# A change to a kernel

A Trainium2 kernel in raw Bass. Each change is traced through the code before it is run; then its result is given, and at the end why.

## The inputs

From the reference program:

~~~python
kernel_name = 'mk_xattn_seq_d2_seqx_r2_630cf9'
~~~

The reference program's inputs, by name, type and shape:

~~~text
x: float32 [32, 224, 512]
ctx_512: float32 [32, 750, 256]
L0_xattn_Wq: float32 [512, 512]
L0_xattn_bq: float32 [512]
L0_xattn_Wk: float32 [256, 512]
L0_xattn_bk: float32 [512]
L0_xattn_Wv: float32 [256, 512]
L0_xattn_bv: float32 [512]
L0_xattn_gamma: float32 [512]
L0_xattn_beta: float32 [512]
L1_xattn_Wq: float32 [512, 512]
L1_xattn_bq: float32 [512]
L1_xattn_Wk: float32 [256, 512]
L1_xattn_bk: float32 [512]
L1_xattn_Wv: float32 [256, 512]
L1_xattn_bv: float32 [512]
L1_xattn_gamma: float32 [512]
L1_xattn_beta: float32 [512]
~~~

## The kernel

This version passes the check below. Parts that the changes do not touch are left out, as marked.

~~~python
from contextlib import ExitStack
import concourse.bass as bass
from concourse import mybir
ALU = mybir.AluOpType
ACT = mybir.ActivationFunctionType
F32 = mybir.dt.float32
F32R = mybir.dt.float32r
LAYERS = 2
EPS = 1e-6
LOOP_TURNS = 2
LOOP_UNITS = 2 * LOOP_TURNS
R_HALF = 1
UNIT_GAP = 3
FIRST, AFTER = -2, 4
LO = 3
def make_schedule(batches):
    last = 2 * (batches - 1) + UNIT_GAP
    def exists(u):
        return 0 <= u <= last and u not in (1, last - 1)
    def count(u):
        return sum(exists(v) for v in range(max(u, -1) + 1))
    class Unit:
        def __init__(self, u, j=None):
            self.u, self.j = u, j
            self.layer = u % 2
            self.batch0 = (u - UNIT_GAP * self.layer) // 2
            self.par = u % 2
            self.par4 = u % 4
            self.slot = self.batch0 % 2
        def at(self, d):
            return Unit(self.u + d, self.j)
        @property
        def first(self):
            return self.j is None and self.batch0 == 0
        @property
        def real(self):
            return self.j is not None or exists(self.u)
        def n(self, d=0, m=1, add=0):
            if self.j is None:
                return m * count(self.u + d) + add
            return self.j * (LOOP_UNITS * m) + (m * (self.u + d) + add)
        def past(self, d):
            return self.j is not None or count(self.u + d) > 0
        def pair0(self):
            n = self.u if self.j is not None else count(self.u)
            return (n - 1) % 2
        def later(self, b):
            return self.j is not None or self.batch0 > b
        def batch(self, m=1, add=0):
            b = m * self.batch0 + add
            return b if self.j is None else self.j * (2 * m) + b
        def turns(self, m=1, add=0):
            b = m * (self.batch0 // 2 + 1) + add
            return b if self.j is None else self.j * m + b
    hi = (batches - 4) // LOOP_TURNS
    return Unit, (LO, hi, batches + AFTER, last)
def build_xattn(nc, x, ctx, weights, out):
    B, T, E = x.shape
    _, M, L = ctx.shape
    P = 128
    TP, TH = T // 2, 2
    MC = 6
    MP = M // MC
    EC, LC = E // P, L // P
    HALF = MC // 2
    SCALE = float(E) ** -0.5
    assert TP <= P and MP <= P and MP * MC == M and TH * TP == T
    Unit, (LO, HI, END, LAST) = make_schedule(B)
    PIECES, RB = 4, 32
    XC, CC = T // RB, -(-M // RB)
    CFULL, CREST = M // RB, M % RB
    PC = CC // PIECES * RB
    with ExitStack() as stack:
        def sb(name, shape, dt=F32):
            return stack.enter_context(nc.sbuf_tensor(name, shape, dt))
        def bank(name):
            return stack.enter_context(nc.psum_tensor(name, [P, 512], F32))
        def sem(name):
            return stack.enter_context(nc.semaphore(name))
# ... lines 80 to 92 left out
        ident = sb("ident", [P, P])
        ones = sb("ones", [P, 2])
        minus_half = sb("minus_half", [P, TH])
        x0 = sb("x0", [P, 2, TH, E])
        x1 = sb("x1", [P, 2, TH, E])
        y_out = sb("y_out", [P, 2, TH, E])
        raw = sb("raw", [P, 2, MC, L])
        xb = sb("xb", [P, EC, XC, RB])
# ... lines 101 to 106 left out
        qT_lo = sb("qT_lo", [P, LC, T], F32R)
        d_col = sb("d_col", [P, TH])
        d_row = sb("d_row", [P, T])
        dot_junk = sb("dot_junk", [P, E])
# ... lines 111 to 114 left out
        psum3 = sb("psum3", [P, HALF, T])
        psum_all = sb("psum_all", [P, T])
        oT_hi = sb("oT_hi", [P, LC, T], F32R)
        oT_lo = sb("oT_lo", [P, LC, T], F32R)
        y = sb("y", [P, 2, TH, E])
        z = sb("z", [P, LAYERS, TH, E])
        bn = sb("bn", [P, 2, TH, 6])
        mv = sb("mv", [P, 2, TH, 2])
        ve = sb("ve", [P, 2, TH])
        rstd = sb("rstd", [P, 2, TH])
        nmr = sb("nmr", [P, 2, TH])
        Wq_raw = y[:, :, :, :].rearrange("p a h e -> p (a h) e")
        WqT = y_out[:, :, :, :].rearrange("p a h e -> p (a h) e")
# ... lines 128 to 133 left out
        pv_bank = [bank("pv_bank0"), bank("pv_bank1")]
        r_psum = oq_bank[R_HALF][0:TP, T:T + TH]
        consts_ready = sem("consts_ready")
        cb_cleared = sem("cb_cleared")
# ... lines 138 to 159 left out
        raw_loaded = [[sem("raw_loaded00"), sem("raw_loaded01")], [sem("raw_loaded10"), sem("raw_loaded11")]]
        x_turned = sem("x_turned")
        ctx_turned = sem("ctx_turned")
        stored = [sem("stored0"), sem("stored1")]
        last_stored = sem("last_stored")
        ctxT_hi_done = sem("ctxT_hi_done")
        ctxT_lo_done = sem("ctxT_lo_done")
        xT_ready = sem("xT_ready")
        xT_hi_done = sem("xT_hi_done")
        xT_lo_done = sem("xT_lo_done")
        dot_done = sem("dot_done")
        d_ready = sem("d_ready")
        d_done = sem("d_done")
        q_ready = sem("q_ready")
        qT_hi_done = sem("qT_hi_done")
        qT_lo_done = sem("qT_lo_done")
        s_ready = sem("s_ready")
        smax_done = sem("smax_done")
        exp_done = sem("exp_done")
        rsum_done = sem("rsum_done")
        probs_done = sem("probs_done")
        psum3_done = sem("psum3_done")
        psum1_done = sem("psum1_done")
        psum_done = sem("psum_done")
        o_ready = sem("o_ready")
        oT_hi_done = sem("oT_hi_done")
        oT_lo_done = sem("oT_lo_done")
        resid_done = sem("resid_done")
        pv_ready = sem("pv_ready")
        y_done = sem("y_done")
        bn_done = sem("bn_done")
        mv_done = sem("mv_done")
        ve_done = sem("ve_done")
        rstd_done = sem("rstd_done")
        nmr_done = sem("nmr_done")
        z_done = sem("z_done")
        zg_done = sem("zg_done")
        ln_done = sem("ln_done")
        last_zg_done = sem("last_zg_done")
        last_ln_done = sem("last_ln_done")
        wait_alone = sem("wait_alone")
        block = stack.enter_context(nc.Block())
        def turns(eng, turn):
            for i in range(FIRST, LOOP_TURNS * LO):
                turn(i, None)
            with eng.Fori(LO, HI) as j:
                for s in range(LOOP_TURNS):
                    turn(s, j)
            for i in range(LOOP_TURNS * HI, END):
                turn(i, None)
        def units(i, j):
            return (lambda d: Unit(2 * (i + d), j)), (lambda d: Unit(2 * (i + d) + 1, j))
        def turned_x(g):
            return t_bank[1][:, 0:2 * T].rearrange("p (e t) -> p e t", e=2)
        def turned_ctx(g):
            return t_bank[1][:, 0:LC * PC].rearrange("p (l m) -> p l m", l=LC)
        def piece(g):
            return slice(g * PC, min((g + 1) * PC, M))
        XB_DMAS, CB_DMAS = P // RB * EC, P // RB * (LC + 1)
        PIECES_OF_PAIR = [-(-2 * (p + 1) * MP // PC) for p in range(HALF)]
        PAIRS_OF_PIECE = [(min((g + 1) * PC, M) - 1) // (2 * MP) + 1 for g in range(PIECES)]
        def x_in(u, h):
            return z[0:TP, 0, h, :] if u.layer else x0[0:TP, u.slot, h, :]
        fold_bank = [score_bank + pv_bank, pv_bank]
        @block.sync
        def _(sp):
            def load_qk(l):
                W = weights[l]
                Wq = W["Wq"].rearrange("(c p) f -> p c f", p=P)
                for half in range(2):
                    cols = slice(half * E // 2, (half + 1) * E // 2)
                    sp.dma_start(Wq_raw[:, :, cols], Wq[:, :, cols]).then_inc(q_loaded[l][half], 16)
                sp.dma_start(Wk_raw, W["Wk"].rearrange("(c p) f -> p c f", p=P)).then_inc(k_loaded[l], 16)
            def load_v(l):
                sp.dma_start(Wv_raw, weights[l]["Wv"].rearrange("(c p) e -> p c e", p=P)).then_inc(v_loaded[l], 16)
            def load_rows(l):
                W = weights[l]
                sp.dma_start(bv_row[:, l, :], W["bv"].partition_broadcast(P)).then_inc(rows_loaded[l], 16)
                sp.dma_start(gamma_row[:, l, :], W["gamma"].partition_broadcast(P)).then_inc(rows_loaded[l], 16)
                sp.dma_start(beta_row[:, l, :], W["beta"].partition_broadcast(P)).then_inc(rows_loaded[l], 16)
            def load_x(u):
                if not u.real:
                    return
                if u.past(-4):
                    sp.wait_ge(resid_done, u.n(-4, 2))
                    sp.sem_inc(wait_alone, 1)
                sp.dma_start(x0[0:TP, u.slot], x[u.batch()].rearrange("(h p) e -> p h e", h=TH)).then_inc(x_loaded[u.slot], 16)
            def load_xb(u):
                if not u.real:
                    return
                if u.past(-2):
                    sp.wait_ge(x_turned, u.batch(2))
                    sp.sem_inc(wait_alone, 1)
                blocks = x[u.batch()].rearrange("(c r) (k b s) -> b k r c s", r=RB, k=EC, s=RB)
                for b in range(P // RB):
                    for k in range(EC):
                        sp.dma_start(xb[b * RB:(b + 1) * RB, k, :, :], blocks[b, k]).then_inc(xb_loaded, 16)
            def load_cb(u):
                if not u.real:
                    return
                if u.past(-2):
                    sp.wait_ge(ctx_turned, u.batch(PIECES))
                    sp.sem_inc(wait_alone, 1)
                src = ctx[u.batch()]
                full = src[0:CFULL * RB, :].rearrange("(c r) (k b s) -> b k r c s", r=RB, k=LC, s=RB)
                rest = src[CFULL * RB:M, :].rearrange("r (k b s) -> b r k s", k=LC, s=RB)
                for b in range(P // RB):
                    for k in range(LC):
                        sp.dma_start(cb[b * RB:(b + 1) * RB, k, 0:CFULL, :], full[b, k]).then_inc(cb_loaded, 16)
                    sp.dma_start(cb[b * RB:b * RB + CREST, :, CFULL, :], rest[b]).then_inc(cb_loaded, 16)
            def load_ctx(u, l):
                if not u.real:
                    return
                if u.past(-4):
                    sp.wait_ge(o_ready, u.n(-1, 2, l - 1))
                    sp.sem_inc(wait_alone, 1)
                cols = slice(l * P, (l + 1) * P)
                src = ctx[u.batch()].rearrange("(c p) l -> p c l", c=MC)
                sp.dma_start(raw[0:MP, u.slot, :, cols], src[:, :, cols]).then_inc(raw_loaded[u.slot][l], 16)
            def store(u):
                if not u.real:
                    return
                rows = out[u.batch()].rearrange("(h p) e -> p h e", h=TH)
                if u.j is None and u.u == LAST:
                    sp.wait_ge(ln_done, u.n(m=2, add=-1))
                    sp.dma_start(rows[:, 0, :], y_out[0:TP, u.slot, 0, :]).then_inc(stored[u.slot], 16)
                    sp.wait_ge(last_ln_done, 1)
                    sp.dma_start(rows[:, 1, :], y_out[0:TP, u.slot, 1, :]).then_inc(last_stored, 16)
                    return
                sp.wait_ge(ln_done, u.n(m=2))
                sp.sem_inc(wait_alone, 1)
                sp.dma_start(rows, y_out[0:TP, u.slot]).then_inc(stored[u.slot], 16)
            start = Unit(0)
            load_qk(0)
            load_xb(start)
            sp.wait_ge(cb_cleared, 1)
            load_cb(start)
            load_x(start)
            load_ctx(start, 0)
            load_ctx(start, 1)
            load_rows(0)
            load_v(0)
            sp.wait_ge(wT_ready, 6)
            load_qk(1)
            load_xb(Unit(2))
            load_x(Unit(2))
            load_cb(Unit(2))
            sp.wait_ge(Wv_lo_done, 1)
            load_v(1)
            load_rows(1)
            def turn(i, j):
                a, b = units(i, j)
                if a(+0).later(1):
                    load_cb(a(+0))
                if a(+1).later(1):
                    load_xb(a(+1))
                if a(+1).later(1):
                    load_x(a(+1))
                if a(+0).later(0):
                    load_ctx(a(+0), 0)
                    load_ctx(a(+0), 1)
                store(b(-2))
# ... lines 322 to 324 left out
            sp.wait_ge(last_stored, 16)
        @block.tensor
        def _(pe):
            def transpose_weights(l):
                banks = fold_bank[l]
                for part in range(6):
                    if part in (0, EC // 2):
                        pe.wait_ge(q_loaded[l][part // (EC // 2)], 16)
                    elif part == EC:
                        pe.wait_ge(k_loaded[l], 16)
                    if part >= len(banks):
                        pe.wait_ge(WqT_done, EC * l + part - len(banks) + 1)
                    b = banks[part % len(banks)]
                    if part < EC:
                        for e in range(EC):
                            ins = nc.tensor.transpose(b[:, e * P:(e + 1) * P], Wq_raw[:, e, part * P:(part + 1) * P], ident[:, :])
                    else:
                        for f in range(2):
                            for c in range(LC):
                                at = f * L + c * P
                                ff = 2 * (part - EC) + f
                                ins = nc.tensor.transpose(b[:, at:at + P], Wk_raw[:, c, ff * P:(ff + 1) * P], ident[:, :])
                    ins.then_inc(wT_ready, 1)
            def fold_weights(l):
                banks = fold_bank[l]
                pe.wait_ge(WqT_done, EC * (l + 1))
                pe.wait_ge(WkT_done, 3 * (l + 1))
                if l > 0:
                    pe.wait_ge(bq_done, l)
                for e in range(EC):
                    b = banks[e % len(banks)]
                    if e >= len(banks):
                        pe.wait_ge(A_lo_done, EC * l + e - len(banks) + 1)
                    for f in range(EC):
                        ins = nc.tensor.matmul(b[:, 0:L + 1], WqT[:, f, e * P:(e + 1) * P], WkT[:, f, :],
                                               start=(f == 0), stop=(f == EC - 1))
                    ins.then_inc(A_ready, 1)
            def fold_beta():
                b = fold_bank[1][0]
                pe.wait_ge(WkT_done, 3 + 2)
                pe.wait_ge(b_loaded[1], 16 * 3)
                for f in range(EC):
                    for e in range(EC):
                        ins = nc.tensor.matmul(b[:, f:f + 1], Wq_raw[:, e, f * P:(f + 1) * P], beta_col[:, e:e + 1],
                                               start=(e == 0), stop=(e == EC - 1))
                ins.then_inc(beta_ready, 1)
            def fold_c(l):
                banks = fold_bank[l]
                pe.wait_ge(b_loaded[l], 16 * (2 + l))
                pe.wait_ge(A_lo_done, EC * l + EC - 1)
                b = banks[0]
                for c in range(LC):
                    for f in range(EC):
                        nc.tensor.matmul(b[:, c:c + 1], WkT[:, f, c * P:(c + 1) * P], bq_col[:, l, f:f + 1],
                                         start=(f == 0), stop=(f == EC - 1))
                for f in range(EC):
                    ins = nc.tensor.matmul(b[:, LC:LC + 1], bk_col[:, l, f:f + 1].to_broadcast([P, P]), bq_col[:, l, f:f + 1],
                                           start=(f == 0), stop=(f == EC - 1))
                ins.then_inc(c_ready, 1)
            def fold_w(l):
                pe.wait_ge(A_lo_done, EC * (l + 1))
                b = fold_bank[l][1]
                for e in range(EC):
                    ins = nc.tensor.transpose(b[:, e * P:(e + 1) * P], w_col[:, e:e + 1].to_broadcast([P, P]), ident[:, :])
                ins.then_inc(w_ready, 1)
            def transpose_x(u, g):
                if u.layer == 0 or not u.real:
                    return
                if g == 0:
                    pe.wait_ge(z_done, u.n(-UNIT_GAP, 2))
                if g == 0:
                    pe.wait_ge(d_done, u.n(-1))
                else:
                    pe.wait_ge(xT_lo_done, u.n(m=2, add=-1))
                b = t_bank[0]
                for e in range(2):
                    for h in range(TH):
                        at = e * T + h * TP
                        ee = 2 * g + e
                        ins = nc.tensor.transpose(b[:, at:at + TP], x_in(u, h)[:, ee * P:(ee + 1) * P],
                                                  ident[0:TP, 0:TP])
                ins.then_inc(xT_ready, 1)
            def spread_d(u):
                if not u.real:
                    return
                pe.wait_ge(dot_done, u.n(m=2))
                b = t_bank[0]
                if u.layer:
                    pe.wait_ge(xT_lo_done, u.n(m=2))
                elif u.past(-1):
                    pe.wait_ge(d_done, u.n(-1))
                for h in range(TH):
                    ins = nc.tensor.transpose(b[:, h * TP:(h + 1) * TP], d_col[0:TP, h:h + 1].to_broadcast([TP, P]),
                                              ident[0:TP, 0:TP])
                ins.then_inc(d_ready, 1)
            def q_product(u, l):
                if not u.real:
                    return
                if u.first and l == 0:
                    pe.wait_ge(A_lo_done, EC * (u.layer + 1))
                if u.past(-2):
                    pe.wait_ge(oT_lo_done, u.n(-2, 2, l - 1))
                    if l == R_HALF:
                        pe.wait_ge(resid_done, u.n(-2, 2))
                o = oq_bank[l][:, 0:T]
                for e in range(EC):
                    if l == 0 and e % 2 == 0:
                        pe.wait_ge(xT_hi_done, u.n(m=2, add=e // 2 - 1))
                    nc.tensor.matmul(o, A_hi[:, u.layer, e, l * P:(l + 1) * P], xT_hi[:, u.par, e, :], start=(e == 0), stop=False)
                    nc.tensor.matmul(o, A_lo[:, u.layer, e, l * P:(l + 1) * P], xT_hi[:, u.par, e, :], start=False, stop=False)
                for e in range(EC):
                    if l == 0 and e % 2 == 0:
                        pe.wait_ge(xT_lo_done, u.n(m=2, add=e // 2 - 1))
                    ins = nc.tensor.matmul(o, A_hi[:, u.layer, e, l * P:(l + 1) * P], xT_lo[:, u.par, e, :],
                                           start=False, stop=(e == EC - 1))
                ins.then_inc(q_ready, 1)
            def score_product(u, p):
                if not u.real:
                    return
                if u.layer == 0:
                    pe.wait_ge(ctxT_hi_done, u.batch(PIECES, PIECES_OF_PAIR[p]))
                    pe.wait_ge(ctxT_lo_done, u.batch(PIECES, PIECES_OF_PAIR[p]))
                if u.first and u.layer == 0 and p == 0:
                    pe.wait_ge(c_done, 1)
                    pe.wait_ge(w_done, 1)
                if u.past(-1) or p == 2:
                    pe.wait_ge(smax_done, u.n(m=6, add=2 * p - 8))
                b = score_bank[(u.pair0() + p) % 2]
                for c in range(2):
                    cols = slice((2 * p + c) * MP, (2 * p + c + 1) * MP)
                    o = b[0:MP, c * T:(c + 1) * T]
                    for l in range(LC):
                        if p == 0 and c == 0:
                            pe.wait_ge(qT_hi_done, u.n(m=2, add=l - 1))
                        nc.tensor.matmul(o, cT_hi[:, u.slot, l, cols], qT_hi[:, l, :], start=(l == 0), stop=False)
                        nc.tensor.matmul(o, cT_lo[:, u.slot, l, cols], qT_hi[:, l, :], start=False, stop=False)
                    for l in range(LC):
                        if p == 0 and c == 0:
                            pe.wait_ge(qT_lo_done, u.n(m=2, add=l - 1))
                        ins = nc.tensor.matmul(o, cT_hi[:, u.slot, l, cols], qT_lo[:, l, :], start=False, stop=(l == LC - 1))
                ins.then_inc(s_ready, 1)
            def o_product(u, l):
                if not u.real:
                    return
                cols = slice(l * P, (l + 1) * P)
                if u.layer == 0:
                    pe.wait_ge(raw_loaded[u.slot][l], u.turns(16))
                if u.at(1).real:
                    pe.wait_ge(qT_lo_done, u.n(1, 2, l - 1))
                elif u.past(-1):
                    pe.wait_ge(resid_done, u.n(-1, 2))
                o = oq_bank[l][:, 0:T]
                for c in range(MC):
                    if l == 0 and c % HALF == 0:
                        pe.wait_ge(probs_done, u.n(m=2, add=c // HALF - 1))
                    ins = nc.tensor.matmul(o, raw[0:MP, u.slot, c, cols], probs[0:MP, u.par4, c, :],
                                           start=(c == 0), stop=(c == MC - 1))
                if l == R_HALF:
                    pe.wait_ge(psum_done, u.n())
                    for h in range(TH):
                        ins = nc.tensor.matmul(r_psum[:, h:h + 1], psum_all[0:MP, h * TP:(h + 1) * TP], ones[0:MP, 0:1],
                                               start=True, stop=True)
                ins.then_inc(o_ready, 1)
            def pv_product(u, h):
                if not u.real:
                    return
                if u.past(-1):
                    pe.wait_ge(y_done, u.n(-1, 2, h - 1))
                if u.first and h == 0:
                    pe.wait_ge(Wv_lo_done, u.layer + 1)
                    pe.wait_ge(c_done, LAYERS)
                    pe.wait_ge(w_done, LAYERS)
                o = pv_bank[h][0:TP, :]
                rows = slice(h * TP, (h + 1) * TP)
                for l in range(LC):
                    if h == 0:
                        pe.wait_ge(oT_hi_done, u.n(m=2, add=l - 1))
                    nc.tensor.matmul(o, oT_hi[:, l, rows], Wv_hi[:, u.layer, l, :], start=(l == 0), stop=False)
                    nc.tensor.matmul(o, oT_hi[:, l, rows], Wv_lo[:, u.layer, l, :], start=False, stop=False)
                for l in range(LC):
                    if h == 0:
                        pe.wait_ge(oT_lo_done, u.n(m=2, add=l - 1))
                    ins = nc.tensor.matmul(o, oT_lo[:, l, rows], Wv_hi[:, u.layer, l, :], start=False, stop=(l == LC - 1))
                ins.then_inc(pv_ready, 1)
            pe.wait_ge(consts_ready, 4)
            def turn(i, j):
                a, b = units(i, j)
                score_product(a(+0), 0)
                o_product(b(-1), 1)
                transpose_x(b(+0), 0)
                score_product(a(+0), 1)
                score_product(a(+0), 2)
                if j is None and i == 0:
                    fold_beta()
                    fold_weights(1)
                    fold_c(1)
                    fold_w(1)
                transpose_x(b(+0), 1)
                pv_product(b(-1), 0)
                q_product(b(+0), 0)
                pv_product(b(-1), 1)
                q_product(b(+0), 1)
                o_product(a(+0), 0)
                spread_d(b(+0))
                score_product(b(+0), 0)
                score_product(b(+0), 1)
                o_product(a(+0), 1)
                score_product(b(+0), 2)
                if j is None and i == -1:
                    transpose_weights(0)
                    fold_weights(0)
                    fold_c(0)
                    fold_w(0)
                q_product(a(+1), 0)
                pv_product(a(+0), 0)
                spread_d(a(+1))
                pv_product(a(+0), 1)
                q_product(a(+1), 1)
                if j is None and i == -1:
                    transpose_weights(1)
                o_product(b(+0), 0)
            turns(pe, turn)
        @block.scalar
        def _(act):
            for l in range(LAYERS):
                W = weights[l]
                act.dma_start(bq_col[:, l, :], W["bq"].rearrange("(c p) -> p c", p=P),
                              allow_slow_non_contiguous=True).then_inc(b_loaded[l], 16)
                act.dma_start(bk_col[:, l, :], W["bk"].rearrange("(c p) -> p c", p=P),
                              allow_slow_non_contiguous=True).then_inc(b_loaded[l], 16)
            act.dma_start(beta_col[:, :], weights[0]["beta"].rearrange("(c p) -> p c", p=P),
                          allow_slow_non_contiguous=True).then_inc(b_loaded[1], 16)
            def WkT_out(l):
                if l:
                    act.wait_ge(c_ready, l)
                act.wait_ge(b_loaded[l], 16 * (2 + l))
                act.activation(WkT[:, :, L:L + 1], bk_col[:, l, :].unsqueeze(2), ACT.Identity).then_inc(WkT_done, 1)
                for g in range(2):
                    b = fold_bank[l][(EC + g) % len(fold_bank[l])]
                    act.wait_ge(wT_ready, 6 * l + EC + g + 1)
                    act.activation(WkT[:, 2 * g:2 * g + 2, 0:L], b[:, :].rearrange("p (f l) -> p f l", f=2),
                                   ACT.Identity).then_inc(WkT_done, 1)
            def A_hi_part(l):
                for e in range(EC):
                    act.wait_ge(A_ready, EC * l + e + 1)
                    act.activation(A_hi[:, l, e, :], fold_bank[l][e % len(fold_bank[l])][:, 0:L], ACT.Identity).then_inc(A_hi_done, 1)
            def Wv_hi_part(l):
                act.wait_ge(v_loaded[l], 16)
                act.activation(Wv_hi[:, l, :, :], Wv_raw, ACT.Identity).then_inc(Wv_hi_done, 1)
            def ctxT_hi(u, g):
                if u.layer or not u.real:
                    return
                act.wait_ge(ctx_turned, u.batch(PIECES, g + 1))
                if u.j is not None or u.batch0 >= 2:
                    act.wait_ge(s_ready, u.n(-1, 3, PAIRS_OF_PIECE[g] - 3))
                cols = piece(g)
                act.activation(cT_hi[:, u.slot, :, cols], turned_ctx(g)[:, :, 0:cols.stop - cols.start],
                               ACT.Identity).then_inc(ctxT_hi_done, 1)
            def xT_hi_part(u, g):
                if not u.real:
                    return
                if u.layer:
                    act.wait_ge(xT_ready, u.batch(2, g + 1))
                    src = t_bank[0][:, 0:2 * T].rearrange("p (e t) -> p e t", e=2)
                else:
                    act.wait_ge(x_turned, u.batch(2, g + 1))
                    src = turned_x(g)
                if u.past(-2) and g == 0:
                    act.wait_ge(q_ready, u.n(-2, 2))
                act.activation(xT_hi[:, u.par, 2 * g:2 * g + 2, :], src, ACT.Identity).then_inc(xT_hi_done, 1)
            def d_out(u):
                if not u.real:
                    return
                act.wait_ge(d_ready, u.n())
                if u.past(-1):
                    act.wait_ge(smax_done, u.n(-1, 6))
                act.activation(d_row[:, :], t_bank[0][:, 0:T], ACT.Identity).then_inc(d_done, 1)
            def q_hi(u, l):
                if not u.real:
                    return
                act.wait_ge(q_ready, u.n(m=2, add=l - 1))
                if u.past(-1) and l == 0:
                    act.wait_ge(s_ready, u.n(-1, 3))
                if u.first and l == 0:
                    act.wait_ge(c_done, u.layer + 1)
                act.activation(qT_hi[:, l, :], oq_bank[l][:, 0:T], ACT.Identity,
                               bias=c_col[:, u.layer, l:l + 1]).then_inc(qT_hi_done, 1)
            def exps(u, half):
                if not u.real:
                    return
                act.wait_ge(smax_done, u.n(m=6, add=HALF * (half + 1) - 6))
                for c in range(HALF * half, HALF * (half + 1)):
                    ins = act.activation(probs[0:MP, u.par4, c, :], probs[0:MP, u.par4, c, :], ACT.Exp,
                                         bias=neg_max[0:MP, u.par4, c:c + 1], scale=-1.0, accum_out=ssum[0:MP, u.par4, c:c + 1])
                ins.then_inc(exp_done, 1)
            def normalise(u, half):
                if not u.real:
                    return
                act.wait_ge(rsum_done, u.n(m=2, add=half - 1))
                for c in range(HALF * half, HALF * (half + 1)):
                    ins = act.activation(probs[0:MP, u.par4, c, :], probs[0:MP, u.par4, c, :], ACT.Identity,
                                         scale=rsum[0:MP, u.par4, c:c + 1])
                ins.then_inc(probs_done, 1)
            def o_hi(u, l):
                if not u.real:
                    return
                act.wait_ge(o_ready, u.n(m=2, add=l - 1))
                if u.past(-1) and l == 0:
                    act.wait_ge(pv_ready, u.n(-1, 2))
                act.activation(oT_hi[:, l, :], oq_bank[l][:, 0:T], ACT.Identity).then_inc(oT_hi_done, 1)
            def standardise(u, h):
                if not u.real:
                    return
                act.wait_ge(nmr_done, u.n(m=2, add=h - 1))
                if u.past(-2):
                    act.wait_ge(zg_done, u.n(-2, 2, h - 1))
                    if u.layer == 0:
                        act.wait_ge(xT_ready, u.batch(2))
                        act.wait_ge(dot_done, u.n(1, 2))
                act.activation(z[0:TP, u.layer, h, :], y[0:TP, u.par, h, :], ACT.Identity, bias=nmr[0:TP, u.par, h:h + 1],
                               scale=rstd[0:TP, u.par, h:h + 1]).then_inc(z_done, 1)
            def turn(i, j):
                a, b = units(i, j)
                ctxT_hi(a(-1), 2)
                d_out(a(-1))
                standardise(a(-2), 0)
                standardise(a(-2), 1)
                ctxT_hi(a(-1), 3)
                o_hi(b(-2), 1)
                xT_hi_part(b(-1), 0)
                if j is None and i == 1:
                    WkT_out(1)
                    Wv_hi_part(0)
                exps(a(-1), 0)
                xT_hi_part(b(-1), 1)
                if j is None and i == 0:
                    WkT_out(0)
                    A_hi_part(0)
                xT_hi_part(a(+0), 0)
                exps(a(-1), 1)
                if j is None and i == 1:
                    A_hi_part(1)
                if j is None and i == 2:
                    Wv_hi_part(1)
                q_hi(b(-1), 0)
                normalise(a(-1), 0)
                normalise(a(-1), 1)
                q_hi(b(-1), 1)
                xT_hi_part(a(+0), 1)
                o_hi(a(-1), 0)
                d_out(b(-1))
                exps(b(-1), 0)
                o_hi(a(-1), 1)
                standardise(b(-2), 0)
                standardise(b(-2), 1)
                ctxT_hi(a(+0), 0)
                q_hi(a(+0), 0)
                normalise(b(-1), 0)
                exps(b(-1), 1)
                normalise(b(-1), 1)
                q_hi(a(+0), 1)
                ctxT_hi(a(+0), 1)
                o_hi(b(-1), 0)
            turns(act, turn)
        @block.vector
        def _(dve):
            def WqT_out(l):
                if l:
                    dve.wait_ge(w_ready, l)
                    dve.wait_ge(rows_loaded[0], 16 * 3)
                for part in range(EC):
                    dve.wait_ge(wT_ready, 6 * l + part + 1)
                    b = fold_bank[l][part % len(fold_bank[l])]
                    if l:
                        dve.tensor_tensor(WqT[:, part, :], b[:, :], gamma_row[:, 0, :], ALU.mult).then_inc(WqT_done, 1)
                    else:
                        dve.tensor_copy(WqT[:, part, :], b[:, :]).then_inc(WqT_done, 1)
            def add_beta_to_bq():
                dve.wait_ge(beta_ready, 1)
                dve.wait_ge(b_loaded[1], 16 * 3)
                dve.tensor_tensor(bq_col[:, 1, :], fold_bank[1][0][:, 0:EC], bq_col[:, 1, :], ALU.add).then_inc(bq_done, 1)
            def A_lo_part(l):
                if l:
                    dve.wait_ge(w_ready, l)
                for e in range(EC):
                    b = fold_bank[l][e % len(fold_bank[l])]
                    dve.wait_ge(A_hi_done, EC * l + e + 1)
                    dve.tensor_tensor(A_lo[:, l, e, :], b[:, 0:L], A_hi[:, l, e, :].bitcast(F32), ALU.subtract)
                    dve.tensor_copy(w_col[:, e:e + 1], b[:, L:L + 1]).then_inc(A_lo_done, 1)
            def take_c(l):
                dve.wait_ge(c_ready, l + 1)
                dve.tensor_copy(c_col[:, l, :], fold_bank[l][0][:, 0:LC + 1]).then_inc(c_done, 1)
            def take_w(l):
                dve.wait_ge(w_ready, l + 1)
                dve.tensor_copy(w_row[:, l, :], fold_bank[l][1][:, 0:E]).then_inc(w_done, 1)
            def Wv_lo_part(l):
                dve.wait_ge(Wv_hi_done, l + 1)
                dve.tensor_tensor(Wv_lo[:, l, :, :], Wv_raw, Wv_hi[:, l, :, :].bitcast(F32), ALU.subtract).then_inc(Wv_lo_done, 1)
            def turn_x(u, g):
                if not u.real:
                    return
                if g == 0:
                    dve.wait_ge(xb_loaded, u.batch(XB_DMAS * 16, XB_DMAS * 16))
                if g:
                    dve.wait_ge(xT_lo_done, u.n(m=2, add=-1))
                elif u.past(-2):
                    dve.wait_ge(ctxT_lo_done, u.batch(PIECES))
                dve.transpose(turned_x(g), xb[:, 2 * g:2 * g + 2, :, :].rearrange("p k c s -> p k (c s)")).then_inc(x_turned, 1)
            def turn_ctx(u, g):
                if not u.real:
                    return
                if g == 0:
                    dve.wait_ge(cb_loaded, u.batch(CB_DMAS * 16, CB_DMAS * 16))
                if g == 0:
                    dve.wait_ge(xT_lo_done, u.n(m=2))
                else:
                    dve.wait_ge(ctxT_lo_done, u.batch(PIECES, g))
                src = cb[:, :, :, :].rearrange("p l c s -> p l (c s)")[:, :, g * PC:(g + 1) * PC]
                dve.transpose(turned_ctx(g), src).then_inc(ctx_turned, 1)
            def ctxT_lo(u, g):
                if u.layer or not u.real:
                    return
                dve.wait_ge(ctxT_hi_done, u.batch(PIECES, g + 1))
                cols = piece(g)
                dve.tensor_tensor(cT_lo[:, u.slot, :, cols], turned_ctx(g)[:, :, 0:cols.stop - cols.start],
                                  cT_hi[:, u.slot, :, cols].bitcast(F32), ALU.subtract).then_inc(ctxT_lo_done, 1)
            def xT_lo_part(u, g):
                if not u.real:
                    return
                dve.wait_ge(xT_hi_done, u.n(m=2, add=g - 1))
                src = t_bank[0][:, 0:2 * T].rearrange("p (e t) -> p e t", e=2) if u.layer else turned_x(g)
                dve.tensor_tensor(xT_lo[:, u.par, 2 * g:2 * g + 2, :], src,
                                  xT_hi[:, u.par, 2 * g:2 * g + 2, :].bitcast(F32), ALU.subtract).then_inc(xT_lo_done, 1)
# ... lines 758 to 775 left out
            def q_lo(u, l):
                if not u.real:
                    return
                if u.first and l == 0:
                    dve.wait_ge(c_done, u.layer + 1)
                dve.wait_ge(qT_hi_done, u.n(m=2, add=l - 1))
                dve.scalar_tensor_tensor(out=qT_lo[:, l, :], in0=oq_bank[l][:, 0:T],
                                         scalar=c_col[:, u.layer, l:l + 1], in1=qT_hi[:, l, :].bitcast(F32),
                                         op0=ALU.add, op1=ALU.subtract).then_inc(qT_lo_done, 1)
            def score_max(u, c):
                if not u.real:
                    return
                if c == 0:
                    dve.wait_ge(d_done, u.n())
                    if u.past(-4):
                        dve.wait_ge(o_ready, u.n(-4, 2))
                        dve.wait_ge(psum3_done, u.n(-4))
                if c % 2 == 0:
                    dve.wait_ge(s_ready, u.n(m=3, add=c // 2 - 2))
                    dve.sem_inc(wait_alone, 1)
                b = score_bank[(u.pair0() + c // 2) % 2]
                dve.tensor_tensor_reduce(probs[0:MP, u.par4, c, :], b[0:MP, (c % 2) * T:(c % 2 + 1) * T], d_row[0:MP, :], -SCALE,
                                         3.4e38, ALU.add, ALU.min, neg_max[0:MP, u.par4, c:c + 1]).then_inc(smax_done, 1)
            def invert_sum(u, half):
                if not u.real:
                    return
                cols = slice(HALF * half, HALF * (half + 1))
                dve.wait_ge(exp_done, u.n(m=2, add=half - 1))
                dve.reciprocal(rsum[0:MP, u.par4, cols], ssum[0:MP, u.par4, cols]).then_inc(rsum_done, 1)
            def o_lo(u, l):
                if not u.real:
                    return
                dve.wait_ge(oT_hi_done, u.n(m=2, add=l - 1))
                dve.tensor_tensor(oT_lo[:, l, :], oq_bank[l][:, 0:T], oT_hi[:, l, :].bitcast(F32),
                                  ALU.subtract).then_inc(oT_lo_done, 1)
            def residual(u, h):
                if not u.real:
                    return
                if h == 0:
                    dve.wait_ge(oT_hi_done, u.n(m=2, add=R_HALF - 1))
                    if u.first:
                        dve.wait_ge(rows_loaded[u.layer], 16 * 3)
                if u.past(-2):
                    dve.wait_ge(z_done, u.n(-2, 2, h - 1))
                if u.layer and h == 0:
                    dve.wait_ge(ln_done, u.n(-UNIT_GAP, 2))
                dve.scalar_tensor_tensor(out=y[0:TP, u.par, h, :], in0=bv_row[0:TP, u.layer, :], scalar=r_psum[:, h:h + 1],
                                         in1=(x0, x1)[u.layer][0:TP, u.slot, h, :],
                                         op0=ALU.mult, op1=ALU.add).then_inc(resid_done, 1)
            def add_pv(u, h):
                if not u.real:
                    return
                dve.wait_ge(pv_ready, u.n(m=2, add=h - 1))
                dve.wait_ge(resid_done, u.n(m=2, add=h - 1))
                dve.tensor_tensor(y[0:TP, u.par, h, :], pv_bank[h][0:TP, :], y[0:TP, u.par, h, :], ALU.add).then_inc(y_done, 1)
            def half_moments(u, h):
                if not u.real:
                    return
                dve.wait_ge(y_done, u.n(m=2, add=h - 1))
                dve.bn_stats(bn[0:TP, u.par, h, :], y[0:TP, u.par, h, :]).then_inc(bn_done, 1)
            def moments(u, h):
                if not u.real:
                    return
                dve.wait_ge(bn_done, u.n(m=2, add=h - 1))
                dve.sem_inc(wait_alone, 1)
                dve.bn_aggr(mv[0:TP, u.par, h, :], bn[0:TP, u.par, h, :]).then_inc(mv_done, 1)
            def add_eps(u):
                if not u.real:
                    return
                dve.wait_ge(mv_done, u.n(m=2))
                dve.tensor_scalar(ve[0:TP, u.par, :], mv[0:TP, u.par, :, 1], EPS, None, ALU.add).then_inc(ve_done, 1)
            def shift(u, h):
                if not u.real:
                    return
                dve.wait_ge(rstd_done, u.n())
                dve.tensor_scalar(nmr[0:TP, u.par, h:h + 1], mv[0:TP, u.par, h, 0:1], rstd[0:TP, u.par, h:h + 1], -1.0,
                                  ALU.mult, ALU.mult).then_inc(nmr_done, 1)
            def finish(u, h):
                dve.wait_ge(z_done, u.n(m=2, add=h - 1))
                dve.wait_ge(stored[u.slot], u.turns(16, -16))
                o = y_out[0:TP, u.slot, h, :]
                dve.tensor_tensor(o, z[0:TP, u.layer, h, :], gamma_row[0:TP, u.layer, :], ALU.mult).then_inc(last_zg_done, 1)
                dve.wait_ge(last_zg_done, 1)
                dve.tensor_tensor(o, o, beta_row[0:TP, u.layer, :], ALU.add).then_inc(last_ln_done, 1)
            def turn(i, j):
                a, b = units(i, j)
                shift(b(-2), 0)
                score_max(b(-1), 2)
                shift(b(-2), 1)
                dot(a(+0), 0)
                dot(a(+0), 1)
                residual(a(-1), 0)
                residual(a(-1), 1)
                score_max(b(-1), 3)
                invert_sum(b(-1), 0)
                o_lo(a(-1), 1)
                score_max(b(-1), 4)
                score_max(b(-1), 5)
                ctxT_lo(a(+0), 0)
                add_pv(a(-1), 0)
                q_lo(a(+0), 0)
                turn_ctx(a(+0), 1)
                invert_sum(b(-1), 1)
                half_moments(a(-1), 0)
                add_pv(a(-1), 1)
                half_moments(a(-1), 1)
                moments(a(-1), 0)
                moments(a(-1), 1)
                ctxT_lo(a(+0), 1)
                q_lo(a(+0), 1)
                if j is None and i == 0:
                    WqT_out(1)
                add_eps(a(-1))
                turn_ctx(a(+0), 2)
                shift(a(-1), 0)
                o_lo(b(-1), 0)
                shift(a(-1), 1)
                ctxT_lo(a(+0), 2)
                score_max(a(+0), 0)
                turn_ctx(a(+0), 3)
                score_max(a(+0), 1)
                ctxT_lo(a(+0), 3)
                xT_lo_part(b(+0), 0)
                o_lo(b(-1), 1)
                score_max(a(+0), 2)
                score_max(a(+0), 3)
                if j is None and i == -1:
                    WqT_out(0)
                    A_lo_part(0)
                    take_c(0)
                    take_w(0)
                turn_x(a(+1), 0)
                score_max(a(+0), 4)
                residual(b(-1), 0)
                invert_sum(a(+0), 0)
                score_max(a(+0), 5)
                if j is None and i == 0:
                    add_beta_to_bq()
                    A_lo_part(1)
                    take_c(1)
                    take_w(1)
                    Wv_lo_part(0)
                if j is None and i == 1:
                    Wv_lo_part(1)
                xT_lo_part(b(+0), 1)
                residual(b(-1), 1)
                dot(b(+0), 0)
                add_pv(b(-1), 0)
                q_lo(b(+0), 0)
                invert_sum(a(+0), 1)
                dot(b(+0), 1)
                half_moments(b(-1), 0)
                xT_lo_part(a(+1), 0)
                turn_x(a(+1), 1)
                q_lo(b(+0), 1)
                add_pv(b(-1), 1)
                moments(b(-1), 0)
                half_moments(b(-1), 1)
                moments(b(-1), 1)
                o_lo(a(+0), 0)
                add_eps(b(-1))
                xT_lo_part(a(+1), 1)
                score_max(b(+0), 0)
                score_max(b(+0), 1)
                turn_ctx(a(+1), 0)
            turns(dve, turn)
            finish(Unit(LAST), 1)
        @block.gpsimd
        def _(pool):
            pool.memset(ident[:, :], 0.0).then_inc(consts_ready, 1)
            pool.memset(ones[:, :], 1.0).then_inc(consts_ready, 1)
            pool.memset(minus_half[:, :], -0.5).then_inc(consts_ready, 1)
            pool.memset(cb[:, :, CFULL, :], 0.0).then_inc(cb_cleared, 1)
            pool.wait_ge(consts_ready, 3)
            pool.affine_select(out=ident[:, :], in_=ident[:, :], compare_op=ALU.not_equal, fill=1.0, base=0,
                               pattern=[[-1, P]], channel_multiplier=1).then_inc(consts_ready, 1)
            pool.wait_ge(consts_ready, 4)
            def sum_thirds(u):
                if not u.real:
                    return
                pool.wait_ge(probs_done, u.n(m=2))
                pool.tensor_tensor(psum3[0:MP, :, :], probs[0:MP, u.par4, 0:HALF, :], probs[0:MP, u.par4, HALF:MC, :],
                                   ALU.add).then_inc(psum3_done, 1)
            def sum_two(u):
                if not u.real:
                    return
                pool.wait_ge(psum3_done, u.n())
                pool.tensor_tensor(psum3[0:MP, 0, :], psum3[0:MP, 0, :], psum3[0:MP, 1, :], ALU.add).then_inc(psum1_done, 1)
            def sum_probs(u):
                if not u.real:
                    return
                pool.wait_ge(psum1_done, u.n())
                if u.past(-1):
                    pool.wait_ge(o_ready, u.n(-1, 2, R_HALF - 1))
                pool.tensor_tensor(psum_all[0:MP, :], psum3[0:MP, 0, :], psum3[0:MP, 2, :], ALU.add).then_inc(psum_done, 1)
            def inverse_deviation(u):
                if not u.real:
                    return
                pool.wait_ge(ve_done, u.n())
                pool.tensor_tensor(rstd[0:TP, u.par, :], ve[0:TP, u.par, :], minus_half[0:TP, :],
                                   ALU.pow).then_inc(rstd_done, 1)
            def scale(u, h):
                if not u.real:
                    return
                if u.j is None and u.u == LAST and h == 1:
                    return
                pool.wait_ge(z_done, u.n(m=2, add=h - 1))
                if u.first and h == 0:
                    pool.wait_ge(rows_loaded[u.layer], 16 * 3)
                if u.layer == 0:
                    if u.past(-1) and h == 0:
                        pool.wait_ge(resid_done, u.n(-1, 2))
                elif (u.j is not None or u.batch0 >= 2) and h == 0:
                    pool.wait_ge(stored[u.slot], u.turns(16, -16))
                pool.tensor_tensor((x1, y_out)[u.layer][0:TP, u.slot, h, :], z[0:TP, u.layer, h, :], gamma_row[0:TP, u.layer, :],
                                   ALU.mult).then_inc(zg_done, 1)
            def add_beta(u, h):
                if not u.real:
                    return
                if u.j is None and u.u == LAST and h == 1:
                    return
                pool.wait_ge(zg_done, u.n(m=2, add=h - 1))
                o = (x1, y_out)[u.layer][0:TP, u.slot, h, :]
                pool.tensor_tensor(o, o, beta_row[0:TP, u.layer, :], ALU.add).then_inc(ln_done, 1)
            def turn(i, j):
                a, b = units(i, j)
                scale(b(-2), 1)
                add_beta(b(-2), 0)
                add_beta(b(-2), 1)
                sum_thirds(b(-1))
                sum_two(b(-1))
                inverse_deviation(a(-1))
                sum_probs(b(-1))
                scale(a(-1), 0)
                add_beta(a(-1), 0)
                scale(a(-1), 1)
                sum_thirds(a(+0))
                sum_two(a(+0))
                add_beta(a(-1), 1)
                inverse_deviation(b(-1))
                sum_probs(a(+0))
                scale(b(-1), 0)
            turns(pool, turn)
_NAMES = ("Wq", "bq", "Wk", "bk", "Wv", "bv", "gamma", "beta")
def kernel(**inputs):
# ... lines 1021 to 1026 left out
    def given(name):
        a = _np.ascontiguousarray(inputs[name])
        arrays[f"in_{name}_dram"] = a
        return nc.dram_tensor(f"in_{name}_dram", a.shape, _mybir.dt.from_np(a.dtype), kind="ExternalInput").ap()
# ... lines 1031 to 1033 left out
    out = nc.dram_tensor("out_0_dram", x.shape, _mybir.dt.float32, kind="ExternalOutput").ap()
# ... lines 1035 to 1038 left out
~~~

## The check

Each version is built for the chip and then run in the instruction-level simulator with its race detector on. The run must end, and the outputs must be finite and agree with the reference within bounds. A version can fail by a data race, a semaphore race, a deadlock, NaN or inf, wrong values, a read of memory that it has not written, or a refusal by the build. The simulator fills memory that was never written with NaN and refuses most reads of bytes that still belong to an earlier tile.

## Change 1, to the kernel above

~~~diff
--- before.py
+++ after.py
@@ -182,6 +182,7 @@
         psum1_done = sem("psum1_done")
         psum_done = sem("psum_done")
         o_ready = sem("o_ready")
+        r_ready = sem("r_ready")
         oT_hi_done = sem("oT_hi_done")
         oT_lo_done = sem("oT_lo_done")
         resid_done = sem("resid_done")
@@ -281,9 +282,9 @@
                     return
                 rows = out[u.batch()].rearrange("(h p) e -> p h e", h=TH)
                 if u.j is None and u.u == LAST:
-                    sp.wait_ge(ln_done, u.n(m=2, add=-1))
+                    sp.wait_ge(last_ln_done, 1)
                     sp.dma_start(rows[:, 0, :], y_out[0:TP, u.slot, 0, :]).then_inc(stored[u.slot], 16)
-                    sp.wait_ge(last_ln_done, 1)
+                    sp.wait_ge(last_ln_done, 2)
                     sp.dma_start(rows[:, 1, :], y_out[0:TP, u.slot, 1, :]).then_inc(last_stored, 16)
                     return
                 sp.wait_ge(ln_done, u.n(m=2))
@@ -479,12 +480,15 @@
                         pe.wait_ge(probs_done, u.n(m=2, add=c // HALF - 1))
                     ins = nc.tensor.matmul(o, raw[0:MP, u.slot, c, cols], probs[0:MP, u.par4, c, :],
                                            start=(c == 0), stop=(c == MC - 1))
-                if l == R_HALF:
-                    pe.wait_ge(psum_done, u.n())
-                    for h in range(TH):
-                        ins = nc.tensor.matmul(r_psum[:, h:h + 1], psum_all[0:MP, h * TP:(h + 1) * TP], ones[0:MP, 0:1],
-                                               start=True, stop=True)
                 ins.then_inc(o_ready, 1)
+            def r_product(u):
+                if not u.real:
+                    return
+                pe.wait_ge(psum_done, u.n())
+                for h in range(TH):
+                    ins = nc.tensor.matmul(r_psum[:, h:h + 1], psum_all[0:MP, h * TP:(h + 1) * TP], ones[0:MP, 0:1],
+                                           start=True, stop=True)
+                ins.then_inc(r_ready, 1)
             def pv_product(u, h):
                 if not u.real:
                     return
@@ -511,6 +515,7 @@
                 a, b = units(i, j)
                 score_product(a(+0), 0)
                 o_product(b(-1), 1)
+                r_product(b(-1))
                 transpose_x(b(+0), 0)
                 score_product(a(+0), 1)
                 score_product(a(+0), 2)
@@ -529,6 +534,7 @@
                 score_product(b(+0), 0)
                 score_product(b(+0), 1)
                 o_product(a(+0), 1)
+                r_product(a(+0))
                 score_product(b(+0), 2)
                 if j is None and i == -1:
                     transpose_weights(0)
@@ -812,7 +818,7 @@
                 if not u.real:
                     return
                 if h == 0:
-                    dve.wait_ge(oT_hi_done, u.n(m=2, add=R_HALF - 1))
+                    dve.wait_ge(r_ready, u.n())
                     if u.first:
                         dve.wait_ge(rows_loaded[u.layer], 16 * 3)
                 if u.past(-2):
@@ -855,7 +861,7 @@
                 dve.wait_ge(stored[u.slot], u.turns(16, -16))
                 o = y_out[0:TP, u.slot, h, :]
                 dve.tensor_tensor(o, z[0:TP, u.layer, h, :], gamma_row[0:TP, u.layer, :], ALU.mult).then_inc(last_zg_done, 1)
-                dve.wait_ge(last_zg_done, 1)
+                dve.wait_ge(last_zg_done, h + 1)
                 dve.tensor_tensor(o, o, beta_row[0:TP, u.layer, :], ALU.add).then_inc(last_ln_done, 1)
             def turn(i, j):
                 a, b = units(i, j)
@@ -939,6 +945,7 @@
                 score_max(b(+0), 1)
                 turn_ctx(a(+1), 0)
             turns(dve, turn)
+            finish(Unit(LAST), 0)
             finish(Unit(LAST), 1)
         @block.gpsimd
         def _(pool):
@@ -966,7 +973,7 @@
                     return
                 pool.wait_ge(psum1_done, u.n())
                 if u.past(-1):
-                    pool.wait_ge(o_ready, u.n(-1, 2, R_HALF - 1))
+                    pool.wait_ge(r_ready, u.n(-1))
                 pool.tensor_tensor(psum_all[0:MP, :], psum3[0:MP, 0, :], psum3[0:MP, 2, :], ALU.add).then_inc(psum_done, 1)
             def inverse_deviation(u):
                 if not u.real:
@@ -977,7 +984,7 @@
             def scale(u, h):
                 if not u.real:
                     return
-                if u.j is None and u.u == LAST and h == 1:
+                if u.j is None and u.u == LAST:
                     return
                 pool.wait_ge(z_done, u.n(m=2, add=h - 1))
                 if u.first and h == 0:
@@ -992,7 +999,7 @@
             def add_beta(u, h):
                 if not u.real:
                     return
-                if u.j is None and u.u == LAST and h == 1:
+                if u.j is None and u.u == LAST:
                     return
                 pool.wait_ge(zg_done, u.n(m=2, add=h - 1))
                 o = (x1, y_out)[u.layer][0:TP, u.slot, h, :]
~~~

### Trace

1. The diff, in order.
 - New semaphore `r_ready`.
 - `store` for LAST: row half 0 waits `last_ln_done` 1, half 1 waits 2.
 - `o_product` loses the `psum_done` wait and the two `r_psum` matmuls, so `o_ready` rides on the last matmul of the O chain.
 - New `r_product(u)`: waits `psum_done`, writes `r_psum` twice, increments `r_ready`.
 - It is called right after `o_product(b(-1), 1)` and `o_product(a(+0), 1)`.
 - `residual`, h == 0: the wait on `oT_hi_done` for half 1 becomes `r_ready >= u.n()`.
 - `finish`: `last_zg_done` is waited at h + 1, and the function is now called for h = 0 and 1.
 - `sum_probs`: the guard on `psum_all` becomes `r_ready >= u.n(-1)`.
 - `scale` and `add_beta` skip both halves of LAST.

2. Counts of `r_ready`. There is one increment per real unit, in PE order, so `u.n()` with m = 1 is the right count. For unit 0, count(0) = 1, and `residual(Unit 0)` waits for 1. Unit 1 does not exist. For unit 2, count is 2 and `sum_probs` waits `u.n(-1)` = count(1) = 1, which is unit 0's `r_product`. In the loop, `self.j * LOOP_UNITS + u + d` gives one per unit, the same form as `psum_done`. At LAST, unit LAST - 1 is absent, so `u.n(-1)` equals the count through LAST - 2. The counts hold.

3. Does the split make a cycle? `r_product` sits where the old block sat in the PE stream, with the same `psum_done` wait. `sum_probs(u)` needs `r_ready` of the previous unit, issued earlier on PE. `residual(u)` needs `r_product(u)`, which needs `probs_done` and Pool's sums, none of which need `residual(u)`. `o_ready` is released earlier than before, which only loosens its waiters. No cycle appears.

4. Who relied on `o_ready` covering the R matmuls? The waiters are `load_ctx`, `score_max`, `o_hi` and formerly `sum_probs`. `load_ctx` protects `raw`, read only by the O chain. `score_max` protects `probs` at distance 4, also read by the O chain, with Pool's read covered by `psum3_done`. `sum_probs` protects `psum_all`, read by the R matmuls, and was moved to `r_ready`. Those three are in order.

5. `o_hi(u, 1)` remains. It does `act.wait_ge(o_ready, u.n(m=2, add=l - 1))`, then reads `oq_bank[1][:, 0:T]`. `R_HALF = 1` and `r_psum = oq_bank[R_HALF][0:TP, T:T + TH]`, so R lies in the same 2 KiB bank, in partitions 0 to TP - 1. For unit 0 the O chain for l = 1 brings `o_ready` to 2. From then on ScalarE may read all of bank `oq_bank[1]`, while TensorE, once `psum_done` reaches 1, writes columns T and T + 1 of it. Does anything order the two? `r_product` waits only on `psum_done`; that comes from Pool through `psum1_done`, `psum3_done` and `probs_done`. None depends on `oT_hi_done` of this unit and half. In the other direction `o_hi` waits on `o_ready`, incremented by the matmul before R, and on `pv_ready` of the previous unit only for l == 0. Neither direction has an edge.

6. The bytes are disjoint: 0:T against T:T + TH. The PSUM page of the Trainium skill states that a TensorE write and a ScalarE or VectorE access to one bank and quadrant at one time raise a collision even at different columns, and that disjoint addresses do not help. So the missing edge is a bank conflict. Could Pool's latency always separate them? Pool's sums start at `probs_done`, as does the last part of the O chain; either may end first, and that is timing, not order. Previously `ins.then_inc(o_ready, 1)` sat on the second R matmul, so `o_hi` began after both writes.

7. `o_lo(u, 1)` on VectorE also reads the bank, after `oT_hi_done`. In the DVE turn, `residual(a(-1), 0)` comes before `o_lo(a(-1), 1)`, and it waits `r_ready`, so that unit is protected by the sequencer wait. For b: `residual(b(-1), 0)` comes after `o_lo(b(-1), 1)`, which waits only `oT_hi_done`. There PE's R write and VectorE's read of the bank are unordered as well.

8. The `residual` hunk. It reads `r_psum[:, h:h + 1]` from `oq_bank[1]` after `r_ready`. The removed wait on `oT_hi_done` placed this VectorE read after ScalarE's read of the same bank. Now, for a-units, `residual(a(-1), 0)` can read while `o_hi(a(-1), 1)` is still reading. Reads against reads are included in the collision rule. For b-units `o_lo(b(-1), 1)` ahead of it on DVE already waited `oT_hi_done`, so that pair is closed.

9. Does the R matmul damage O data? With `start=True` it clears written-bits over the bank, but not data; the O chain in that bank is complete by PE order. The next group there, where unit u + 2 is real, is `q_product(.., 1)`, starting with its own `start`, behind `oT_lo_done` and `resid_done`. Values stay right.

10. The tail. `finish(Unit(LAST), 0)` waits z half 0 and `stored`, writes `y_out` half 0, increments `last_zg_done` to 1, waits 1, adds beta, and brings `last_ln_done` to 1. Half 1 takes both to 2 with waits of 2. SP's waits 1 and 2 match. Is anybody left waiting for LAST's `zg_done` or `ln_done`? `standardise` uses `u.n(-2)`, `residual` `u.n(-3)`, and `store` takes the special branch, so nobody does. The row 0 store increments `stored` by 16 while `finish(.., 1)` waits a value already reached and passed in `finish(.., 0)`; the wait cannot be satisfied by that later increment. Gamma and beta rows are long loaded through `residual`'s wait. The new DVE operands are SBUF F32 and legal.

11. Ranking. Counts, order of progress, values and tail all hold. The unordered pair in step 5 exists for every unit, first at unit 0, with those of steps 7 and 8 behind it. The forecast is a reported race on the bank `oq_bank[1]` between the R matmul and `o_hi(u, 1)`, or between `residual` and `o_hi(u, 1)`. The remaining doubt is whether the detector judges by bank or by byte; the check's bank-conflict wording favours the former.

Verdict before the run: it fails with a data race (chance of passing: 7 in 100).

### Result

The version failed with a data race.

~~~text
PsumBankConflict: PSUM bank conflict (core 0): Activation READ(oq_bank1) and the earlier PE WRITE(oq_bank1) both use PSUM bank 5, partitions 0-31, and nothing orders them: the earlier instruction is PE instruction #204 and engine Activation is only synchronized with PE instructions through #202.
Prior Instruction I-1113 :  PE Matmult out=[dt.float32@oq_bank1_set+225:[[512, 112], [1, 1]]] in=[dt.float32@ones_set:[[2, 125], [1, 1]], dt.float32@psum_all_set+112:[[224, 125], [1, 112]]] start_tensor_calc=True stop_tensor_calc=True tile_size=(128, 128) tile_position=(0, 0)  update:S[r_ready]++1
Current Instruction I-4156 : ACT Activation wait:S[o_ready]>=2 out=[dt.float32r@oT_hi_set+224:[[448, 128], [1, 224]]] in=[dt.float32@oq_bank1_set:[[512, 128], [1, 224]], 0, 1, 0] func=ActivationFunctionType.Identity  update:S[oT_hi_done]++1
~~~

## Trying a fix

Step 5 found this: PE #204 writes `oq_bank1` column 225, the second R product, while `o_ready>=2` covers Activation's read through #202 only. `o_hi` for half 1 must wait `r_ready`, which also closes step 7; restoring `oT_hi_done` in `residual` closes step 8. Making `r_product` wait for `o_lo` would deadlock a-units.

~~~diff
--- before.py
+++ after.py
@@ -636,4 +636,6 @@
                     return
                 act.wait_ge(o_ready, u.n(m=2, add=l - 1))
+                if l == R_HALF:
+                    act.wait_ge(r_ready, u.n())
                 if u.past(-1) and l == 0:
                     act.wait_ge(pv_ready, u.n(-1, 2))
@@ -820,4 +822,5 @@
                 if h == 0:
                     dve.wait_ge(r_ready, u.n())
+                    dve.wait_ge(oT_hi_done, u.n(m=2, add=R_HALF - 1))
                     if u.first:
                         dve.wait_ge(rows_loaded[u.layer], 16 * 3)
~~~

`o_hi` for half 1 now follows both R writes, `o_lo` follows `o_hi`, and `residual` again follows ScalarE's read. `r_ready` rises once per real unit, so `u.n()` fits. The dependencies match the working kernel's, where `o_ready` came after R, so no cycle should appear. The remaining risk is an ordering that the earlier `o_ready` supplied elsewhere, or a fault in the DVE tail; steps 4 and 10 give neither, so passing is likely. Chance of passing: 91 in 100.

The patched version passed the check.

The run confirms that the two waits suffice in the simulator; the patched version was not run on a chip. They cure the fault and keep `r_product`, `r_ready` and the new tail. Given up are the earlier start of `o_hi` for half 1 and of `residual` before it; `load_ctx` and `score_max` keep the earlier `o_ready`. The line in `residual` was not tested alone. The printed code shows no other place to mend.

## Why change 1 failed

The rule is in the Trainium skill's PSUM page: two engines in one bank and quadrant need an order, disjoint columns included. Before the change `o_ready` rose with the second R matmul, and `residual` waited for `oT_hi_done`. By that page the chip would be harmed too whenever the accesses overlap: it raises `PSUM_COLLISION`, and colliding readers mostly get wrong data. Not run on a chip.

The trace in hindsight. The forecast was right. Step 5 decided it, and step 6 supplied the bank rule; the message names that very pair. It settles step 11's doubt: the detector judges by bank and partitions. Step 11's "the check's bank-conflict wording" is false: the check as printed names a data race and does not mention banks.

Step 5's "may read all of bank" is false: the read is 0:T, as step 6 has it. Step 6's "as does the last part of the O chain" is false for l = 1: the `probs_done` wait stands under `if l == 0`. Step 9's "Values stay right" holds for written-bits only; on a chip colliding reads mostly return wrong data.

Step 7's "unordered as well" is false for every b-unit but LAST. Ahead of `o_lo(b(-1), 1)` VectorE runs `xT_lo_part(b(+0), 0)`, whose `xT_hi_done` wait leads through `xT_ready` to `transpose_x(b(+0), 0)`. TensorE issues that after `r_product(b(-1))`. Only for LAST is no such later unit real. The remaining pair of step 7 and the pair of step 8 were not reported; the patched version orders both. It keeps the tail of step 10 and the counts of step 2 as they were, and its pass agrees with both steps.

To carry over. When a semaphore increment moves to an earlier matmul, list every PSUM write left after it and check each waiter's bank and quadrant against those writes, even where the columns are disjoint.
